# A change to a kernel

A Trainium2 kernel in Tile for eight cores. Each change is traced through the code before it is run; then its result is given, and at the end why.

## The inputs

From the reference program:

~~~python
kernel_name = 'mk_adj_preln_d2_adj_r2_8a7747'
~~~

The reference program's inputs, by name, type and shape, before any split over the cores:

~~~text
x: bfloat16 [1354, 128]
adj: bfloat16 [1354, 1354]
L0_gnn_weight: bfloat16 [128, 128]
L0_gnn_bias: bfloat16 [128]
L1_gnn_Wq: bfloat16 [1024, 128]
L1_gnn_Wk: bfloat16 [1024, 128]
L1_gnn_Wv: bfloat16 [1024, 128]
L1_gnn_Wo: bfloat16 [128, 1024]
~~~

## The kernel

This version passes the check below. Lines that stand in the diff are not repeated here, as marked.

~~~python
import math
import concourse.bass as bass
from concourse import mybir, bass_isa
from concourse.masks import make_identity
BF = mybir.dt.bfloat16
F32 = mybir.dt.float32
AF = mybir.ActivationFunctionType
OP = mybir.AluOpType
AX = mybir.AxisListType
ET = mybir.EngineType
N = 1354
D = 128
H = 8
NT = 11
TAIL = N - 128 * (NT - 1)
HPC = 16
GPC = HPC * N
R = 170
GP = R * 128
QC = 452
AC = 339
ATMAX = 0.5 * math.log(1.996 / 0.004)
SCALE = D ** -0.5
QKLIM = (40.0 / SCALE) ** 2
ADJLIM = 15.0 ** 2
def input_shard_spec():
    return {}
def tsz(t):
    return 128 if t < NT - 1 else TAIL
def kernel(tc, ins, outs):
    nc = tc.nc
    x, adj = ins["x"], ins["adj"]
    W, bias = ins["L0_gnn_weight"], ins["L0_gnn_bias"]
    Wo = ins["L1_gnn_Wo"]
    out = outs[0]
    V_, S_, P_, T_ = nc.vector, nc.scalar, nc.gpsimd, nc.tensor
    pid = nc.sync.partition_id()
    r0 = nc.sync.snap(pid * 169 + (pid // 4), min_val=0, max_val=1184)
    off = nc.sync.snap((pid % 4) * 32, min_val=0, max_val=96)
    import contextlib
    with contextlib.ExitStack() as es:
        cs = es.enter_context(tc.sbuf_pool(name="cs", bufs=1))
        ps = es.enter_context(tc.psum_pool(name="ps", bufs=2))
        dr = es.enter_context(tc.tile_pool(name="dr", bufs=1, space=bass.MemoryType.DRAM))
        es2 = contextlib.ExitStack()
        pr = es2.enter_context(tc.sbuf_pool(name="pr", bufs=1))
        def pS(dtype=F32):
            if dtype is F32:
                return ps.tile([128, 3, 512], F32, name="S", tag="S")
            return ps.tile([128, 3072], BF, name="Sb", tag="S")
        def pA(dtype=F32):
# ... lines 52 to 307 stand in the diff
        x1m = cs.tile([128, 2, D], F32, name="x1m")
        P_.tensor_scalar_mul(x1m[:, 0, :], x1[:, 0, :], mcol[:])
        st2 = cs.tile([128, 2, 6], F32, name="st2")
        mv2 = cs.tile([128, 2, 2], F32, name="mv2")
        h1 = cs.tile([128, 2, D], BF, name="h1")
# ... lines 313 to 321 stand in the diff
        p = pA(BF)
# ... lines 323 to 420 stand in the diff
        def slow_path():
            with tc.For_i(0, HPC, 1) as hd:
# ... lines 423 to 441 stand in the diff
                    for gi in range(3):
                        w_ = QC if gi < 2 else 450
                        T_.matmul(s[0:k, gi, 0:w_], lhsT=qh[:, n * 128:n * 128 + k], rhs=kh[:, gi * QC:gi * QC + w_],
                                  start=True, stop=True)
                    ar = wk.tile([128, 3, QC], BF, name="far", bufs=1)
                    V_.memset(ar[:, 2, 448:452], 0.0)
                    nc.sync.dma_start(out=ar[0:k].rearrange("p a b -> p (a b)")[:, 0:N], in_=adj[n * 128:n * 128 + k, :])
                    sc = wk.tile([128, 3 * QC], F32, name="fsc", bufs=1)
                    for gi in range(3):
                        w_ = QC if gi < 2 else 450
                        V_.scalar_tensor_tensor(sc[0:k, gi * QC:gi * QC + w_], ar[0:k, gi, 0:w_], 2.0 / SCALE,
                                                s[0:k, gi, 0:w_], OP.mult, OP.add)
                    mx = wk.tile([128, 1], F32, name="fmx", bufs=1)
                    V_.reduce_max(mx[0:k], sc[0:k, 0:N], axis=AX.X)
                    V_.tensor_scalar_mul(mx[0:k], mx[0:k], -SCALE)
                    pb = wk.tile([128, N], BF, name="fpb", bufs=1)
                    S_.activation(pb[0:k], sc[0:k, 0:N], AF.Exp, scale=SCALE, bias=mx[0:k])
                    pt_ = wk.tile([128, NT, 128], BF, name="fpt", bufs=1)
                    p = pS(BF)
                    for t in range(NT):
                        m = tsz(t)
                        T_.transpose(p[0:m, t * 128:t * 128 + k], pb[0:k, t * 128:t * 128 + m], ident[0:k, 0:k])
                    for t in range(NT):
                        m = tsz(t)
                        V_.tensor_copy(pt_[0:m, t, 0:k], p[0:m, t * 128:t * 128 + k])
                    a = pS()[:, 0, :]
                    for t in range(NT):
                        m = tsz(t)
                        T_.matmul(a[0:32, 0:k], lhsT=vv[0:m, t, :], rhs=pt_[0:m, t, 0:k], start=(t == 0), stop=(t == NT - 1))
                    ot = wk.tile([9, 128], BF, name="fot", bufs=1)
                    V_.tensor_copy(ot[:, 0:k], a[0:9, 0:k])
                    nc.sync.dma_start(out=dO[9:18, bass.ds(hb + (96 + n * 128), k)], in_=ot[:, 0:k])
        def guard():
            f = nc.values_load(flag[:], min_val=0, max_val=1)
# ... lines 476 to 481 stand in the diff
            n_ = 128 if b == 0 else 42
            fs = nc.sync.value_load(flag[:], min_val=0, max_val=1)
            dv = dO[bass.ds(fs * 9, 9), bass.ds(96 - off, GP)].rearrange("e (r j) -> r e j", j=128)
            oi = wk.tile([128, 9, 128], BF, name=f"oi{b}", bufs=1)
# ... lines 486 to 493 stand in the diff
            rc = wk.tile([128, 128], F32, name=f"rc{b}", bufs=1)
            V_.tensor_scalar_max(rc[:, 0:n_], p[:, 0:n_], 1e-36)
            V_.reciprocal(rc[:, 0:n_], rc[:, 0:n_])
            yield
            p = pA(BF)
            for h in range(H):
                T_.transpose(p[:, h * 128:h * 128 + n_], oi[0:n_, h, :], ident[0:n_, 0:n_])
            oT = wk.tile([128, H, 128], BF, name=f"oT{b}", bufs=1)
            V_.tensor_mul(oT[:, :, 0:n_], p[:].rearrange("p (h r) -> p h r", h=H)[:, :, 0:n_],
                          rc[:, 0:n_].unsqueeze(1).to_broadcast([128, H, n_]))
            yield
            p = pA()
            for h in range(H):
                T_.matmul(p[0:n_, 0:D], lhsT=oT[:, h, 0:n_], rhs=woT[:, h, :], start=(h == 0), stop=(h == H - 1))
            ys = wk.tile([128, D], BF, name=f"ys{b}", bufs=1)
            if b == 1:
                P_.memset(ys[:], 0.0)
            V_.tensor_add(ys[0:n_], p[0:n_, 0:D], x1m[:, 0, :] if b == 0 else x1[0:n_, 1, :])
            ev = wk.tile([128, 8, D], BF, name=f"ev{b}", bufs=1)
            with tc.collective(replica_groups=[list(range(8))], shared_outs=[ev[:]], sems=1) as cc:
                (recv,) = cc.sems
                cc.remote_dma_broadcast_einops(ev[:], ys[:], remote_sem=recv, repeat="R p f -> S p R f")
                cc.wait_inc(recv, 16, acquire=[ev[:]])
            every[b] = ev
            if b == 0:
# ... lines 519 to 537 stand in the diff
        def av(i):
            hd, t = units[i]
            m = tsz(t)
            if t == 0:
                acc[hd] = pA()
# ... lines 543 to 549 stand in the diff
                V_.tensor_copy(ot[:], a[:, 0:AC])
                for c in range(4):
                    ln = AC if c < 3 else N - 3 * AC
# ... lines 553 to 563 stand in the diff
                s = pS()
                for gi in range(3):
                    T_.matmul(s[0:m, gi, 0:QC], lhsT=kT[32 * gi:32 * gi + H, hd, t * 128:t * 128 + m],
                              rhs=qT[32 * gi:32 * gi + H, hd, :], start=True, stop=True, tile_position=(32 * gi, 0))
                pe = wk.tile([128, 3 * QC], BF, name="pe", bufs=3)
                S_.activation(pe[0:m].rearrange("p (a b) -> p a b", b=QC), s[0:m, :, 0:QC], AF.Exp, scale=SCALE)
# ... lines 570 to 579 stand in the diff
                av(i)
        for _ in project(1):
            pass
~~~

## The check

Each version is built for the chip and then run in the instruction-level simulator with its race detector on. The run must end, and the outputs must be finite and agree with the reference within bounds. A version can fail by a data race, a semaphore race, a deadlock, NaN or inf, wrong values, a read of memory that it has not written, or a refusal by the build. The simulator fills memory that was never written with NaN and refuses most reads of bytes that still belong to an earlier tile. Tile gives a tile its slot at its first write; tiles of one tag take their slots in the order in which the code first writes them, while other ready work may be reordered; a deadlock over slots is found when the kernel is built.

## Change 1, to the kernel above

~~~diff
--- before.py
+++ after.py
@@ -52,256 +52,270 @@
             if dtype is F32:
                 return ps.tile([128, 512], F32, name="A", tag="A")
             return ps.tile([128, 1024], BF, name="Ab", tag="A")
-        xs = pr.tile([128, NT, D], BF, name="xs")
-        V_.memset(xs[:, NT - 1, :], 0.0)
-        nc.sync.dma_start(out=xs[:, 0:NT - 1, :], in_=x[0:1280, :].rearrange("(t p) d -> p t d", p=128))
-        nc.sync.dma_start(out=xs[0:TAIL, NT - 1, :], in_=x[1280:N, :])
+        xo = cs.tile([128, 2, D], BF, name="xo")
+        V_.memset(xo[:], 0.0)
         Ws = cs.tile([128, D], BF, name="Ws")
         nc.scalar.dma_start(out=Ws[:], in_=W[:, :])
-        bcol = cs.tile([128, 1], BF, name="bcol")
-        nc.scalar.dma_start(out=bcol[:], in_=bias[:].rearrange("(p o) -> p o", o=1))
         brow = cs.tile([128, D], BF, name="brow")
-        nc.scalar.dma_start(out=brow[:], in_=bias[:].rearrange("(o d) -> o d", o=1).partition_broadcast(128)
-                            if False else bias[:].partition_broadcast(128))
-        xo = cs.tile([128, 2, D], BF, name="xo")
-        V_.memset(xo[:], 0.0)
+        nc.scalar.dma_start(out=brow[:], in_=bias[:].partition_broadcast(128))
+        S_.preload_act_table_set("natural_log_exp_and_others")
+        nc.sync.dma_start(out=xo[:, 0, :], in_=x[bass.ds(r0, 128), :])
+        nc.sync.dma_start(out=xo[0:42, 1, :], in_=x[bass.ds(r0 + 128, 42), :])
         ao = pr.tile([128, 2, N], BF, name="ao")
         nc.sync.dma_start(out=ao[:, 0, :], in_=adj[bass.ds(r0, 128), :])
-        nc.sync.dma_start(out=ao[0:1, 1, :], in_=adj[bass.ds(r0 + 169, 1), :])
-        nc.sync.dma_start(out=ao[1:42, 1, :], in_=adj[bass.ds(r0 + 128, 41), :])
-        nc.sync.dma_start(out=xo[:, 0, :], in_=x[bass.ds(r0, 128), :])
-        nc.sync.dma_start(out=xo[0:1, 1, :], in_=x[bass.ds(r0 + 169, 1), :])
-        nc.sync.dma_start(out=xo[1:42, 1, :], in_=x[bass.ds(r0 + 128, 41), :])
+        nc.sync.dma_start(out=ao[0:42, 1, :], in_=adj[bass.ds(r0 + 128, 42), :])
         ad = pr.tile([128, NT, N], BF, name="ad")
         for k in range(5):
             nc.sync.dma_start(out=ad[:, 2 * k:2 * k + 2, :],
                               in_=adj[256 * k:256 * k + 256, :].rearrange("(t p) m -> p t m", p=128))
         nc.sync.dma_start(out=ad[0:TAIL, NT - 1, :], in_=adj[1280:N, :])
+        ident = cs.tile([128, 128], BF, name="ident")
+        make_identity(nc, ident[:])
+        hp = cs.tile([128, 4], F32, name="hp")
+        P_.memset(hp[:], 0.5)
+        hm = cs.tile([128, 2], F32, name="hm")
+        P_.memset(hm[:], -0.5)
+        xt = cs.tile([128, 2, D + 2], BF, name="xt")
+        P_.memset(xt[:], 0.0)
+        sup = cs.tile([128, 2, D], F32, name="sup")
+        P_.memset(sup[:], 0.0)
         wraw = {}
-        for nm in ("q", "k", "v"):
+        for nm in ("k", "q", "v"):
             w = pr.tile([128, H, D], BF, name="w" + nm)
-            nc.scalar.dma_start(out=w[:], in_=ins["L1_gnn_W" + nm][:, :].rearrange("(j h) d -> j h d", h=H))
+            pat = "(h j) d -> j h d" if nm == "v" else "(j h) d -> j h d"
+            nc.gpsimd.dma_start(out=w[:], in_=ins["L1_gnn_W" + nm][:, :].rearrange(pat, h=H))
             wraw[nm] = w
         wo = cs.tile([128, 128, H], BF, name="wo")
-        nc.scalar.dma_start(out=wo[:], in_=Wo[:, :].rearrange("o (j h) -> o j h", h=H))
-        ident = cs.tile([128, 128], BF, name="ident")
-        make_identity(nc, ident[:])
+        nc.gpsimd.dma_start(out=wo[:], in_=Wo[:, :].rearrange("o (j h) -> o j h", h=H))
         qT = cs.tile([128, HPC, QC], BF, name="qT")
         P_.memset(qT[:, :, 450:452], 0.0)
         kT = cs.tile([128, HPC, N], BF, name="kT")
-        Vt = cs.tile([128, NT, HPC, 32], BF, name="Vt")
-        P_.memset(Vt[:], 0.0)
-        P_.memset(Vt[:, :, :, 8:9], 1.0)
         E = cs.tile([128, NT, 3 * QC], BF, name="E")
         P_.memset(E[:, :, N:], 0.0)
-        fill = cs.tile([18, 128], BF, name="fill")
-        P_.memset(fill[:], 0.0)
         mrow = cs.tile([1, 4], F32, name="mrow")
         P_.memset(mrow[:], 0.0)
         P_.memset(mrow[:, 0:1], 1.0)
+        mcol = cs.tile([128, 1], F32, name="mcol")
+        P_.memset(mcol[:], 1.0)
+        fill = cs.tile([18, 128], BF, name="fill")
+        P_.memset(fill[:], 0.0)
+        bnd = cs.tile([128, 8], F32, name="bnd")
+        P_.memset(bnd[:], 0.0)
+        Vt = cs.tile([128, HPC, NT, 32], BF, name="Vt")
+        P_.memset(Vt[:], 0.0)
+        P_.memset(Vt[:, :, :, 8:9], 1.0)
         dm = dr.tile([4, 1], F32, name="dm")
         nc.gpsimd.dma_start(out=dm[:, :].rearrange("a b -> b a"), in_=mrow[:])
-        mcol = cs.tile([128, 1], F32, name="mcol")
-        P_.memset(mcol[:], 1.0)
-        dq = {nm: dr.tile([H, GP], BF, name="d" + nm) for nm in "qkv"}
+        nc.gpsimd.dma_start(out=mcol[0:1, :], in_=dm[bass.ds(nc.gpsimd.partition_id() % 4, 1), :])
+        dqa = {nm: dr.tile([H, 16384], BF, name="da" + nm) for nm in "qk"}
+        dq = {nm: dr.tile([H, GP], BF, name="d" + nm) for nm in "qk"}
+        dvn = dr.tile([GP, H], BF, name="dvn")
         dO = dr.tile([18, GP + 96], BF, name="dO")
         nc.gpsimd.dma_start(out=dO[:, 0:96], in_=fill[:, 0:96])
         nc.gpsimd.dma_start(out=dO[:, 96 + GPC:GP + 96], in_=fill[:, 0:GP - GPC])
-        nc.sync.dma_start(out=mcol[0:1, :], in_=dm[bass.ds(pid % 4, 1), :])
-        lnb = cs.tile([128, 1], F32, name="lnb")
-        P_.memset(lnb[:], -20.0 * math.log(2.0))
         _c = [0]
-        def col(n=NT):
+        def col(n=2, dt=F32):
             _c[0] += 1
-            return cs.tile([128, n], F32, name=f"c{_c[0]}")
-        st = cs.tile([128, NT, 6], F32, name="st")
-        mv = cs.tile([128, NT, 2], F32, name="mv")
-        for t in range(NT):
-            V_.bn_stats(st[:, t, :], xs[:, t, :])
-            V_.bn_aggr(mv[:, t, :], st[:, t, :])
-        g = pr.tile([128, NT, D], BF, name="g")
-        for t in range(NT):
-            V_.tensor_scalar(g[:, t, :], xs[:, t, :], mv[:, t, 0:1], 0.0, OP.subtract, OP.max)
-        sq = cs.tile([128, NT * 2], F32, name="sq")
-        V_.tensor_scalar_add(sq[:, 0:NT], mv[:, :, 1], 1e-5)
-        gg = pr.tile([128, NT, D], F32, name="gg")
-        V_.tensor_mul(gg[:], g[:], g[:])
-        V_.reduce_sum(sq[:, NT:], gg[:], axis=AX.X)
-        bsq = cs.tile([128, D], F32, name="bsq")
-        bn2 = col(1)
-        V_.tensor_mul(bsq[:], brow[:], brow[:])
-        V_.reduce_sum(bn2[:], bsq[:], axis=AX.X)
-        bnv = col(1)
-        S_.activation(bnv[:], bn2[:], AF.Sqrt)
-        V_.tensor_scalar_max(bnv[:], bnv[:], 1e-15)
-        bth = col(1)
-        S_.activation(bth[:], bnv[:], AF.Tanh)
+            return cs.tile([128, n], dt, name=f"c{_c[0]}")
+        man = es.enter_context(tc.manual_schedule(engines={ET.PE, ET.Activation, ET.DVE}))
+        blocks = ((0, 128), (128, R))
+        junk = cs.tile([128, D], F32, name="junk")
+        junk2 = cs.tile([128, D], F32, name="junk2")
+        st = cs.tile([128, 2, 6], F32, name="st")
+        mv = cs.tile([128, 2, 2], F32, name="mv")
+        g = cs.tile([128, 2, D], BF, name="g")
+        for b in range(2):
+            V_.bn_stats(st[:, b, :], xo[:, b, :])
+        for b in range(2):
+            V_.bn_aggr(mv[:, b, :], st[:, b, :])
+        for b in range(2):
+            V_.tensor_scalar(g[:, b, :], xo[:, b, :], mv[:, b, 0:1], 0.0, OP.subtract, OP.max)
+        ve, rve, sg, xn2 = col(), col(), col(), col()
+        V_.tensor_scalar_add(ve[:], mv[:, :, 1], 1e-5)
+        V_.reciprocal(rve[:], ve[:])
+        pW = pA(BF)
+        T_.transpose(pW[:, 0:128], Ws[:], ident[:])
+        pg = pA(BF)
+        for b in range(2):
+            T_.transpose(pg[:, b * 128:b * 128 + 128], g[:, b, :], ident[:])
+        gT = cs.tile([128, 256], BF, name="gT")
+        V_.tensor_copy(gT[:], pg[:, 0:256])
+        WTx = cs.tile([128, D + 1], BF, name="WTx")
+        S_.activation(WTx[:, 0:128], pW[:, 0:128], AF.Copy)
+        bn2, bnv, bt, b0, b1, bth, bf_, y2, y21 = [col(1) for _ in range(9)]
+        V_.scalar_tensor_tensor(junk2[:], brow[:], 1.0, brow[:], OP.mult, OP.mult, accum_out=bn2[:])
+        P_.tensor_tensor(bnv[:], bn2[:], hp[:, 0:1], OP.pow)
+        P_.tensor_scalar_max(bnv[:], bnv[:], 1e-15)
+        r, xn = col(), col()
+        P_.tensor_tensor(r[:], rve[:], hp[:, 0:2], OP.pow)
+        S_.activation(bt[:], bnv[:], AF.Exp, scale=-2.0)
+        V_.tensor_scalar(b0[:], bt[:], -1.0, 1.0, OP.mult, OP.add)
+        V_.tensor_scalar_add(b1[:], bt[:], 1.0)
+        V_.tensor_tensor(bth[:], b0[:], b1[:], OP.divide)
         V_.tensor_scalar_min(bth[:], bth[:], 0.996)
-        bf_ = col(1)
-        V_.reciprocal(bf_[:], bnv[:])
-        V_.tensor_mul(bf_[:], bf_[:], bth[:])
-        y2 = col(1)
+        V_.tensor_tensor(bf_[:], bth[:], bnv[:], OP.divide)
         V_.tensor_mul(y2[:], bth[:], bth[:])
-        hbc = cs.tile([128, 1], BF, name="hbc")
-        V_.tensor_mul(hbc[:], bcol[:], bf_[:])
         hbr = cs.tile([128, D], F32, name="hbr")
         V_.tensor_scalar_mul(hbr[:], brow[:], bf_[:])
-        WTx = cs.tile([128, D + 1], BF, name="WTx")
-        p = pA(BF)
-        T_.transpose(p[:, 0:128], Ws[:], ident[:])
-        V_.tensor_copy(WTx[:, 0:128], p[:, 0:128])
-        p = pA()
-        T_.matmul(p[:, 0:1], lhsT=Ws[:], rhs=hbc[:], start=True, stop=True)
-        V_.tensor_copy(WTx[:, 128:129], p[:, 0:1])
-        gT = pr.tile([128, NT * 128], BF, name="gT")
-        p = pS(BF)
-        for t in range(NT):
-            T_.transpose(p[:, t * 128:t * 128 + 128], g[:, t, :], ident[:])
-        S_.activation(gT[:, 0:704], p[:, 0:704], AF.Copy)
-        V_.tensor_copy(gT[:, 704:], p[:, 704:1408])
-        Gp = [pS(), pS()]
-        def G(t, a, b):
-            return Gp[t // 6][:, (t % 6) // 2, (t % 2) * 160 + a:(t % 2) * 160 + b]
-        for t in range(NT):
-            T_.matmul(G(t, 0, 129), lhsT=gT[:, t * 128:t * 128 + 128], rhs=WTx[:], start=True, stop=True)
+        V_.tensor_scalar_add(y21[:], y2[:], 1.0)
+        zc = col(1)
+        V_.scalar_tensor_tensor(junk2[:], WTx[:, 0:128], 1.0, hbr[:], OP.mult, OP.mult, accum_out=zc[:])
+        V_.tensor_copy(WTx[:, 128:129], zc[:])
+        for b in range(2):
+            S_.activation(junk[:], g[:, b, :], AF.Square, accum_out=sg[:, b:b + 1])
+        Gp = pA()
+        for b in range(2):
+            T_.matmul(Gp[:, 160 * b:160 * b + 129], lhsT=gT[:, b * 128:b * 128 + 128], rhs=WTx[:], start=True, stop=True)
         gq = col()
-        junk = cs.tile([128, D], F32, name="junk")
-        for t in range(NT):
-            S_.activation(junk[:], G(t, 0, 128), AF.Square, accum_out=gq[:, t:t + 1])
-        dh0 = col()
-        for i, (a, b) in enumerate(((0, 6), (6, 11))):
-            n_ = b - a
-            src = Gp[i][:, :, 0:320].rearrange("p a (b c) -> p a b c", c=160)[:, :, :, 128]
-            if n_ == 6:
-                V_.tensor_copy(dh0[:, 0:6].rearrange("p (a b) -> p a b", b=2), src)
+        for b in range(2):
+            S_.activation(junk[:], Gp[:, 160 * b:160 * b + 128], AF.Square, accum_out=gq[:, b:b + 1])
+        V_.tensor_mul(xn2[:], sg[:], rve[:])
+        V_.tensor_scalar_max(xn2[:], xn2[:], 1e-30)
+        P_.tensor_tensor(xn[:], xn2[:], hp[:, 0:2], OP.pow)
+        mxn2, mxn, imx, dh2, k0, ixn = [col() for _ in range(6)]
+        V_.tensor_mul(mxn2[:], gq[:], rve[:])
+        V_.tensor_scalar_max(mxn2[:], mxn2[:], 1e-30)
+        P_.tensor_tensor(mxn[:], mxn2[:], hp[:, 0:2], OP.pow)
+        def artanh2(src, cap):
+            nd, ln, o = col(4), col(4), col()
+            V_.tensor_scalar(nd[:, 0:2], src, cap, 1.0, OP.min, OP.add)
+            V_.tensor_scalar(nd[:, 2:4], src, cap, 1.0, OP.min, OP.subtract)
+            V_.tensor_scalar_mul(nd[:, 2:4], nd[:, 2:4], -1.0)
+            S_.activation(ln[:], nd[:], AF.Ln)
+            V_.tensor_sub(o[:], ln[:, 0:2], ln[:, 2:4])
+            return o
+        at1 = artanh2(xn[:], 0.99999988)
+        V_.tensor_tensor(k0[:], at1[:], xn[:], OP.divide)
+        s2, tt, t1, t0, al, k1 = [col() for _ in range(6)]
+        V_.tensor_mul(s2[:], mxn[:], k0[:])
+        S_.activation(tt[:], s2[:], AF.Exp, scale=-1.0)
+        V_.reciprocal(imx[:], mxn[:])
+        dsrc = Gp[:, 0:320].rearrange("p (b c) -> p b c", c=160)[:, :, 128]
+        V_.scalar_tensor_tensor(dh2[:], dsrc, 2.0, r[:], OP.mult, OP.mult)
+        V_.tensor_mul(k1[:], imx[:], dh2[:])
+        V_.tensor_scalar(t0[:], tt[:], -1.0, 1.0, OP.mult, OP.add)
+        V_.tensor_scalar_add(t1[:], tt[:], 1.0)
+        V_.tensor_tensor(al[:], t0[:], t1[:], OP.divide)
+        V_.tensor_scalar_min(al[:], al[:], 0.996)
+        xy2, x2, Ap, Q, q_, P1, u_, w_, den, rd, rd2, am = [col() for _ in range(12)]
+        V_.tensor_mul(xy2[:], al[:], k1[:])
+        V_.tensor_mul(x2[:], al[:], al[:])
+        V_.tensor_mul(am[:], al[:], imx[:])
+        V_.tensor_scalar_add(Ap[:], xy2[:], y21[:])
+        V_.tensor_scalar(Q[:], x2[:], -1.0, 1.0, OP.mult, OP.add)
+        V_.scalar_tensor_tensor(q_[:], x2[:], y2[:], xy2[:], OP.mult, OP.add)
+        V_.tensor_mul(P1[:], Ap[:], al[:])
+        V_.tensor_mul(u_[:], Ap[:], xy2[:])
+        V_.tensor_scalar(den[:], q_[:], 1.0, 1e-15, OP.add, OP.max)
+        V_.tensor_mul(P1[:], P1[:], P1[:])
+        V_.scalar_tensor_tensor(w_[:], Q[:], y2[:], u_[:], OP.mult, OP.add)
+        V_.reciprocal(rd[:], den[:])
+        V_.tensor_mul(w_[:], w_[:], Q[:])
+        V_.tensor_mul(rd2[:], rd[:], rd[:])
+        h2, hn, ac, bc, ihn, ra = [col() for _ in range(6)]
+        V_.tensor_add(h2[:], P1[:], w_[:])
+        V_.tensor_mul(h2[:], h2[:], rd2[:])
+        V_.tensor_scalar_max(h2[:], h2[:], 1e-30)
+        P_.tensor_tensor(hn[:], h2[:], hp[:, 0:2], OP.pow)
+        V_.tensor_mul(ac[:], Ap[:], am[:])
+        V_.tensor_mul(rd2[:], r[:], rd[:])
+        V_.tensor_mul(ac[:], ac[:], rd2[:])
+        V_.tensor_mul(bc[:], Q[:], rd[:])
+        V_.tensor_scalar_mul(ac[:], ac[:], 0.5)
+        V_.tensor_scalar_mul(bc[:], bc[:], 0.5)
+        at2_ = artanh2(hn[:], 0.996)
+        V_.reciprocal(ihn[:], hn[:])
+        V_.tensor_mul(ra[:], at2_[:], ihn[:])
+        V_.tensor_mul(ac[:], ac[:], ra[:])
+        V_.tensor_mul(xt[:, :, D], bc[:], ra[:])
+        for b, (c0, c1) in enumerate(blocks):
+            V_.tensor_scalar_mul(xt[0:c1 - c0, b, 0:D], Gp[0:c1 - c0, 160 * b:160 * b + 128], ac[0:c1 - c0, b:b + 1])
+        xe = cs.tile([128, 8, 2 * (D + 2)], BF, name="xe")
+        with tc.collective(replica_groups=[list(range(8))], shared_outs=[xe[:]], sems=1) as cc:
+            (recv,) = cc.sems
+            cc.remote_dma_broadcast_einops(xe[:], xt[:].rearrange("p b f -> p (b f)"), remote_sem=recv,
+                                           repeat="R p f -> S p R f")
+            cc.wait_inc(recv, 16, acquire=[xe[:]])
+        aoT = pr.tile([128, 16, R], BF, name="aoT")
+        for b in range(2):
+            p = pS(BF)
+            pv = p[:].rearrange("p (t c) -> p t c", c=256)
+            kk = (128, 42)[b]
+            for c in range(8):
+                m0 = 169 * c + c // 4 + 128 * b
+                T_.transpose(pv[0:kk, c, 0:128], ao[:, 0, m0:m0 + kk], ident[:])
+                T_.transpose(pv[0:kk, c, 128:R], ao[0:42, 1, m0:m0 + kk], ident[0:42, 0:42])
+            if b == 0:
+                S_.activation(aoT[0:kk, 8 * b:8 * b + 8, :], pv[0:kk, 0:8, 0:R], AF.Copy)
             else:
-                V_.tensor_copy(dh0[:, 6:10].rearrange("p (a b) -> p a b", b=2), src[:, 0:2, :])
-                V_.tensor_copy(dh0[:, 10:11], src[:, 2, 0:1])
-        sr = cs.tile([128, NT * 2], F32, name="sr")
-        S_.activation(sr[:], sq[:], AF.Sqrt)
-        gqr = col()
-        S_.activation(gqr[:], gq[:], AF.Sqrt)
-        r = col()
-        V_.reciprocal(r[:], sr[:, 0:NT])
-        xn = col()
-        V_.tensor_mul(xn[:], sr[:, NT:], r[:])
-        V_.tensor_scalar_max(xn[:], xn[:], 1e-15)
-        mxn = col()
-        V_.tensor_mul(mxn[:], gqr[:], r[:])
-        V_.tensor_scalar_max(mxn[:], mxn[:], 1e-15)
-        imx = col()
-        V_.reciprocal(imx[:], mxn[:])
-        dh = col()
-        V_.tensor_mul(dh[:], dh0[:], r[:])
-        xc = col()
-        V_.tensor_scalar_min(xc[:], xn[:], 0.99999988)
-        def artanh2(dst, src):
-            dn, nu = col(), col()
-            V_.tensor_scalar(dn[:], src, -1.0, 1.0, OP.mult, OP.add)
-            V_.reciprocal(dn[:], dn[:])
-            V_.scalar_tensor_tensor(nu[:], src, 1.0, dn[:], OP.add, OP.mult)
-            S_.activation(dst, nu[:], AF.Ln)
-        at2 = col()
-        artanh2(at2[:], xc[:])
-        ixn = col()
-        V_.reciprocal(ixn[:], xn[:])
-        s2 = col()
-        V_.tensor_mul(s2[:], mxn[:], ixn[:])
-        V_.tensor_mul(s2[:], s2[:], at2[:])
-        tt = col()
-        S_.activation(tt[:], s2[:], AF.Exp, scale=-1.0)
-        t1, al = col(), col()
-        V_.tensor_scalar_add(t1[:], tt[:], 1.0)
-        V_.reciprocal(t1[:], t1[:])
-        V_.tensor_scalar(al[:], tt[:], -1.0, 1.0, OP.mult, OP.add)
-        V_.tensor_mul(al[:], al[:], t1[:])
-        V_.tensor_scalar_min(al[:], al[:], 0.996)
-        am, xy, x2, den, A, B = [col() for _ in range(6)]
-        V_.tensor_mul(am[:], al[:], imx[:])
-        V_.tensor_mul(xy[:], am[:], dh[:])
-        V_.tensor_mul(x2[:], al[:], al[:])
-        e1 = col()
-        V_.tensor_scalar(e1[:], xy[:], 2.0, 1.0, OP.mult, OP.add)
-        V_.scalar_tensor_tensor(den[:], x2[:], y2[:], e1[:], OP.mult, OP.add)
-        V_.tensor_scalar_max(den[:], den[:], 1e-15)
-        V_.reciprocal(den[:], den[:])
-        V_.scalar_tensor_tensor(A[:], e1[:], y2[:], am[:], OP.add, OP.mult)
-        V_.tensor_mul(A[:], A[:], den[:])
-        V_.tensor_scalar(B[:], x2[:], -1.0, 1.0, OP.mult, OP.add)
-        V_.tensor_mul(B[:], B[:], den[:])
-        w1, w2, w3 = col(), col(), col()
-        V_.tensor_mul(w1[:], A[:], mxn[:])
-        V_.tensor_mul(w1[:], w1[:], w1[:])
-        V_.tensor_mul(w2[:], A[:], dh[:])
-        V_.tensor_mul(w3[:], B[:], y2[:].to_broadcast([128, NT]))
-        V_.scalar_tensor_tensor(w3[:], w2[:], 2.0, w3[:], OP.mult, OP.add)
-        V_.tensor_mul(w3[:], w3[:], B[:])
-        V_.tensor_add(w1[:], w1[:], w3[:])
-        V_.tensor_scalar_max(w1[:], w1[:], 1e-30)
-        hn = col()
-        S_.activation(hn[:], w1[:], AF.Ln, scale=float(2.0 ** 40))
-        S_.activation(hn[:], hn[:], AF.Exp, scale=0.5, bias=lnb[:])
-        hc, at, ra = col(), col(), col()
-        V_.tensor_scalar_min(hc[:], hn[:], 0.996)
-        artanh2(at[:], hc[:])
-        V_.reciprocal(ra[:], hn[:])
-        V_.scalar_tensor_tensor(ra[:], at[:], 0.5, ra[:], OP.mult, OP.mult)
-        ac = col()
-        V_.tensor_mul(ac[:], A[:], r[:])
-        V_.tensor_mul(ac[:], ac[:], ra[:])
-        xt = pr.tile([128, NT, D + 1], BF, name="xt")
-        V_.tensor_mul(xt[:, :, D], B[:], ra[:])
-        for t in range(NT):
-            if t % 2:
-                S_.activation(xt[:, t, 0:D], G(t, 0, 128), AF.Copy, scale=ac[:, t:t + 1])
-            else:
-                V_.tensor_scalar_mul(xt[:, t, 0:D], G(t, 0, 128), ac[:, t:t + 1])
-        aoT = pr.tile([128, NT, R], BF, name="aoT")
-        p = pS(BF)
-        pv = p[:].rearrange("p (t c) -> p t c", c=256)
-        for t in range(NT):
+                V_.tensor_copy(aoT[0:kk, 8 * b:8 * b + 8, :], pv[0:kk, 0:8, 0:R])
+        wT = {}
+        def flip(nm):
+            w = pr.tile([128, H * 128], BF, name="wT" + nm)
+            p = pA(BF)
+            for h in range(H):
+                T_.transpose(p[:, h * 128:h * 128 + 128], wraw[nm][:, h, :], ident[:])
+            V_.tensor_copy(w[:], p[:])
+            wT[nm] = w
+        def e_step(t):
             m = tsz(t)
-            T_.transpose(pv[0:m, t, 0:128], ao[:, 0, t * 128:t * 128 + m], ident[:])
-            T_.transpose(pv[0:m, t, 128:R], ao[0:42, 1, t * 128:t * 128 + m], ident[0:42, 0:42])
-        V_.tensor_copy(aoT[:, 0:10, :], pv[:, 0:10, 0:R])
-        V_.tensor_copy(aoT[0:TAIL, 10, :], pv[0:TAIL, 10, 0:R])
-        sp = pS()
-        for b, (c0, c1) in enumerate(((0, 128), (128, R))):
-            for t in range(NT):
-                m = tsz(t)
-                T_.matmul(sp[0:c1 - c0, b, 0:D + 1], lhsT=aoT[0:m, t, c0:c1], rhs=xt[0:m, t, :],
-                          start=(t == 0), stop=(t == NT - 1))
-        sup = cs.tile([128, 2, D], F32, name="sup")
-        P_.memset(sup[:], 0.0)
+            p = pS(BF)
+            for n in range(NT):
+                k = tsz(n)
+                T_.transpose(p[0:m, n * 128:n * 128 + k], ad[0:k, n, t * 128:t * 128 + m], ident[0:k, 0:k])
+            S_.activation(E[0:m, t, 0:N], p[0:m, 0:N], AF.Exp, scale=2.0)
+        for nm in "kqv":
+            flip(nm)
+        e_step(0)
+        e_step(1)
+        e_step(2)
+        pd = pA()
+        def d_step(t):
+            m = tsz(t)
+            for n in range(NT):
+                k = tsz(n)
+                T_.matmul(pd[0:m, 0:m], lhsT=ad[0:k, n, t * 128:t * 128 + m], rhs=ad[0:k, n, t * 128:t * 128 + m],
+                          start=(t == 0 and n == 0), stop=(t == NT - 1 and n == NT - 1), skip_group_check=True)
+        sp = pA()
+        xv = xe[:].rearrange("p c (b f) -> p c b f", b=2)
+        for b, (c0, c1) in enumerate(blocks):
+            i_ = 0
+            for bb in range(2):
+                for c in range(8):
+                    kk = 128 if bb == 0 else (42 if c in (3, 7) else 41)
+                    T_.matmul(sp[0:c1 - c0, 160 * b:160 * b + D + 1], lhsT=aoT[0:kk, 8 * bb + c, c0:c1],
+                              rhs=xv[0:kk, c, bb, 0:D + 1], start=(i_ == 0), stop=(i_ == 15))
+                    i_ += 1
+        spc = col()
         for b, n_ in ((0, 128), (1, 42)):
-            V_.scalar_tensor_tensor(sup[0:n_, b, :], hbr[0:n_, :], sp[0:n_, b, D:D + 1], sp[0:n_, b, 0:D],
+            V_.tensor_copy(spc[0:n_, b:b + 1], sp[0:n_, 160 * b + D:160 * b + D + 1])
+        for b, n_ in ((0, 128), (1, 42)):
+            V_.scalar_tensor_tensor(sup[0:n_, b, :], hbr[0:n_, :], spc[0:n_, b:b + 1], sp[0:n_, 160 * b:160 * b + D],
                                     OP.mult, OP.add)
-        s4 = col(4)
+        s4, n4 = col(4), col(4)
         for b in range(2):
             S_.activation(junk[:], sup[:, b, :], AF.Square, accum_out=s4[:, b:b + 1])
         rsu = cs.tile([128, 2, D], F32, name="rsu")
+        for b in range(2):
+            V_.scalar_tensor_tensor(junk2[:], sup[:, b, :], 0.0, sup[:, b, :], OP.max, OP.mult, accum_out=s4[:, 2 + b:3 + b])
         V_.tensor_scalar_max(rsu[:], sup[:], 0.0)
-        rs2 = cs.tile([128, 2, D], F32, name="rs2")
-        V_.tensor_mul(rs2[:], rsu[:], rsu[:])
-        V_.reduce_sum(s4[:, 2:4], rs2[:], axis=AX.X)
-        n4 = col(4)
-        hp = cs.tile([128, 4], F32, name="hp")
-        P_.memset(hp[:, 0:2], 0.5)
-        P_.memset(hp[:, 2:4], 0.5)
-        hm = cs.tile([128, 2], F32, name="hm")
-        P_.memset(hm[:], -0.5)
-        P_.tensor_scalar_max(n4[:], s4[:], 1e-30)
-        P_.tensor_tensor(n4[:], n4[:], hp[:], OP.pow)
-        f2, n2, c2, tq = col(2), col(2), col(2), col(2)
-        i4 = col(4)
-        V_.reciprocal(i4[:, 0:2], n4[:, 0:2])
-        V_.scalar_tensor_tensor(f2[:], n4[:, 0:2], ATMAX, i4[:, 0:2], OP.min, OP.mult)
+        V_.tensor_scalar_max(s4[:], s4[:], 1e-30)
+        P_.tensor_tensor(n4[:], s4[:], hp[:], OP.pow)
+        e_step(3)
+        for t in range(5):
+            d_step(t)
+        f2, n2, c2, tq, u0, u1, i4 = [col() for _ in range(7)]
+        V_.reciprocal(i4[:], n4[:, 0:2])
+        V_.scalar_tensor_tensor(f2[:], n4[:, 0:2], ATMAX, i4[:], OP.min, OP.mult)
         V_.tensor_mul(n2[:], f2[:], n4[:, 2:4])
         V_.tensor_scalar_max(n2[:], n2[:], 1e-15)
-        S_.activation(tq[:], n2[:], AF.Tanh)
+        S_.activation(tq[:], n2[:], AF.Exp, scale=-2.0)
         V_.reciprocal(c2[:], n2[:])
-        V_.scalar_tensor_tensor(c2[:], tq[:], 0.996, c2[:], OP.min, OP.mult)
         V_.tensor_mul(c2[:], c2[:], f2[:])
+        V_.tensor_scalar(u0[:], tq[:], -1.0, 1.0, OP.mult, OP.add)
+        V_.tensor_scalar_add(u1[:], tq[:], 1.0)
+        V_.tensor_tensor(u0[:], u0[:], u1[:], OP.divide)
+        V_.scalar_tensor_tensor(c2[:], u0[:], 0.996, c2[:], OP.min, OP.mult)
         x1 = cs.tile([128, 2, D], F32, name="x1")
         for b in range(2):
             V_.scalar_tensor_tensor(x1[:, b, :], rsu[:, b, :], c2[:, b:b + 1], xo[:, b, :], OP.mult, OP.add)
@@ -313,9 +327,11 @@
         rst = col(2)
         for b in range(2):
             V_.bn_stats(st2[:, b, :], x1[:, b, :])
+        for b in range(2):
             V_.bn_aggr(mv2[:, b, :], st2[:, b, :])
         P_.tensor_scalar_add(rst[:], mv2[:, :, 1], 1e-5)
         P_.tensor_tensor(rst[:], rst[:], hm[:], OP.pow)
+        e_step(4)
         for b in range(2):
             V_.tensor_scalar(h1[:, b, :], x1[:, b, :], mv2[:, b, 0:1], rst[:, b:b + 1], OP.subtract, OP.mult)
         h1T = cs.tile([128, R], BF, name="h1T")
@@ -323,98 +339,91 @@
         T_.transpose(p[:, 0:128], h1[:, 0, :], ident[:])
         T_.transpose(p[:, 128:R], h1[0:42, 1, :], ident[0:42, 0:42])
         V_.tensor_scalar_max(h1T[:], p[:, 0:R], 0.0)
-        wT = {}
-        for nm in "qkv":
-            w = pr.tile([128, H * 128], BF, name="wT" + nm)
+        gsq = []
+        def qkv(nm, b, on_act):
+            c0, c1 = blocks[b]
+            n_ = c1 - c0
+            p = pS()
+            for hf in range(2):
+                T_.matmul(p[0:n_, hf, :], lhsT=h1T[:, c0:c1], rhs=wT[nm][:, hf * 512:hf * 512 + 512],
+                          start=True, stop=True)
+            sb = pr.tile([128, H, 128], BF, name="qkvsb", bufs=6)
+            src = p[0:n_, 0:2, :].rearrange("p a b -> p (a b)")
+            dst = sb[0:n_, :, :].rearrange("p a b -> p (a b)")
+            if on_act:
+                S_.activation(dst, src, AF.Copy)
+            else:
+                V_.tensor_copy(dst, src)
+            if nm == "v":
+                nc.sync.dma_start(out=dvn[c0 * 128:c1 * 128, :].rearrange("(r j) h -> r (j h)", j=128), in_=dst)
+                return
+            if b == 0:
+                nc.sync.dma_start(out=dqa[nm][:, :].rearrange("h (r j) -> r h j", j=128), in_=sb[:])
+            nc.gpsimd.dma_start(out=dq[nm][:, :].rearrange("h (r j) -> r h j", j=128)[c0:c1], in_=sb[0:n_])
+            sqt = pr.tile([128, H, 128], BF, name="sqt", bufs=4)
+            P_.tensor_mul(sqt[0:n_], sb[0:n_], sb[0:n_])
+            gsq.append((n_, sqt))
+        def load_heads(d0, d1):
+            src = dqa if d1 <= 12 else dq
+            n_ = d1 - d0
+            hv = {nm: src[nm][:, bass.ds(off + d0 * N, n_ * N)].rearrange("h (D n) -> h D n", n=N) for nm in "qk"}
+            for gi in range(3):
+                nc.sync.dma_start(out=kT[32 * gi:32 * gi + H, d0:d1, :], in_=hv["k"])
+            for gi in range(3):
+                w_ = QC if gi < 2 else 450
+                nc.sync.dma_start(out=qT[32 * gi:32 * gi + H, d0:d1, 0:w_], in_=hv["q"][:, :, gi * QC:gi * QC + w_])
+        def load_v(hd):
+            for t0_, n_ in ((0, 1280), (1280, TAIL)):
+                src = dvn[bass.ds(off + (hd * N + t0_), n_), :]
+                if t0_ == 0:
+                    nc.sync.dma_start(out=Vt[:, hd, 0:10, 0:H], in_=src.rearrange("(t m) h -> m t h", m=128))
+                else:
+                    nc.sync.dma_start(out=Vt[0:TAIL, hd, 10, 0:H], in_=src)
+        qkv("k", 0, True)
+        qkv("q", 0, False)
+        load_heads(0, 2)
+        qkv("v", 0, True)
+        qkv("v", 1, False)
+        load_v(0)
+        e_step(5)
+        qkv("k", 1, False)
+        e_step(6)
+        qkv("q", 1, False)
+        load_heads(2, 12)
+        for t in range(7, NT):
+            e_step(t)
+        for t in range(5, NT):
+            d_step(t)
+        dg = cs.tile([128, 128], F32, name="dg")
+        V_.tensor_mul(dg[:], pd[:, 0:128], ident[:])
+        V_.reduce_sum(bnd[:, 4:5], dg[:], axis=AX.X)
+        load_v(1)
+        load_heads(12, 16)
+        woT = cs.tile([128, H, D], BF, name="woT")
+        def flip_wo():
             p = pA(BF)
             for h in range(H):
-                T_.transpose(p[:, h * 128:h * 128 + 128], wraw[nm][:, h, :], ident[:])
-            V_.tensor_copy(w[:], p[:])
-            wT[nm] = w
-        woT = cs.tile([128, H, D], BF, name="woT")
-        p = pA(BF)
-        for h in range(H):
-            T_.transpose(p[:, h * 128:h * 128 + 128], wo[:, :, h], ident[:])
-        V_.tensor_copy(woT[:].rearrange("p a b -> p (a b)"), p[:])
-        i_ = 0
-        gsq = []
-        for nm in "kqv":
-            for b, (c0, c1) in enumerate(((0, 128), (128, R))):
-                n_ = c1 - c0
-                p = pS()
-                for hf in range(2):
-                    T_.matmul(p[0:n_, hf, :], lhsT=h1T[:, c0:c1], rhs=wT[nm][:, hf * 512:hf * 512 + 512],
-                              start=True, stop=True)
-                sb = pr.tile([128, H, 128], BF, name="qkvsb", bufs=6)
-                src = p[0:n_, 0:2, :].rearrange("p a b -> p (a b)")
-                dst = sb[0:n_, :, :].rearrange("p a b -> p (a b)")
-                if i_ % 2 == 0:
-                    S_.activation(dst, src, AF.Copy)
-                else:
-                    V_.tensor_copy(dst, src)
-                i_ += 1
-                if nm != "v":
-                    sqt = pr.tile([128, H, 128], BF, name="sqt", bufs=2)
-                    P_.tensor_mul(sqt[0:n_], sb[0:n_], sb[0:n_])
-                    gsq.append((nm, n_, sqt))
-                dv = dq[nm][:, :].rearrange("h (r j) -> r h j", j=128)
-                if b == 0:
-                    nc.sync.dma_start(out=dv[0:128], in_=sb[:])
-                else:
-                    nc.sync.dma_start(out=dv[169:170], in_=sb[0:1])
-                    nc.sync.dma_start(out=dv[128:169], in_=sb[1:42])
-        for t in range(NT):
-            m = tsz(t)
-            p = pS(BF)
-            for n in range(NT):
-                k = tsz(n)
-                T_.transpose(p[0:m, n * 128:n * 128 + k], ad[0:k, n, t * 128:t * 128 + m], ident[0:k, 0:k])
-            S_.activation(E[0:m, t, 0:N], p[0:m, 0:N], AF.Exp, scale=2.0)
-        bnd = cs.tile([128, 8], F32, name="bnd")
-        P_.memset(bnd[:], 0.0)
-        for i, (nm, n_, sqt) in enumerate(gsq):
+                T_.transpose(p[:, h * 128:h * 128 + 128], wo[:, :, h], ident[:])
+            V_.tensor_copy(woT[:].rearrange("p a b -> p (a b)"), p[:])
+        flag = cs.tile([1, 1], mybir.dt.int32, name="flag")
+        def bound_qk(i):
+            n_, sqt = gsq[i]
             p = pA()
             for h in range(H):
                 T_.matmul(p[0:n_, 0:128], lhsT=ident[0:n_, 0:n_], rhs=sqt[0:n_, h, :], start=(h == 0), stop=(h == H - 1))
             V_.reduce_max(bnd[0:n_, i:i + 1], p[0:n_, 0:128], axis=AX.X)
-        p = pA()
-        for t in range(NT):
-            m = tsz(t)
-            for n in range(NT):
-                k = tsz(n)
-                T_.matmul(p[0:m, 0:m], lhsT=ad[0:k, n, t * 128:t * 128 + m], rhs=ad[0:k, n, t * 128:t * 128 + m],
-                          start=(t == 0 and n == 0), stop=(t == NT - 1 and n == NT - 1), skip_group_check=True)
-        dg = cs.tile([128, 128], F32, name="dg")
-        V_.tensor_mul(dg[:], p[:, 0:128], ident[:])
-        V_.reduce_sum(bnd[:, 4:5], dg[:], axis=AX.X)
-        bal = cs.tile([128, 8], F32, name="bal")
-        P_.partition_all_reduce(bal[:], bnd[:], channels=128, reduce_op=bass_isa.ReduceOp.max)
-        b3 = cs.tile([1, 4], F32, name="b3")
-        flag = cs.tile([1, 1], mybir.dt.int32, name="flag")
-        V_.tensor_tensor(b3[:, 0:1], bal[0:1, 0:1], bal[0:1, 1:2], OP.max)
-        V_.tensor_tensor(b3[:, 1:2], bal[0:1, 2:3], bal[0:1, 3:4], OP.max)
-        V_.tensor_mul(b3[:, 0:1], b3[:, 0:1], b3[:, 1:2])
-        V_.tensor_single_scalar(b3[:, 0:1], b3[:, 0:1], QKLIM, OP.is_ge)
-        V_.tensor_single_scalar(b3[:, 1:2], bal[0:1, 4:5], ADJLIM, OP.is_ge)
-        V_.tensor_tensor(flag[:], b3[:, 0:1], b3[:, 1:2], OP.max)
-        def heads(nm):
-            return dq[nm][:, bass.ds(off, GPC)].rearrange("h (D n) -> h D n", n=N)
-        for (d0, d1) in ((0, 4), (4, 16)):
-            for gi in range(3):
-                nc.sync.dma_start(out=kT[32 * gi:32 * gi + H, d0:d1, :], in_=heads("k")[:, d0:d1, :])
-                w_ = QC if gi < 2 else 450
-                nc.sync.dma_start(out=qT[32 * gi:32 * gi + H, d0:d1, 0:w_],
-                                  in_=heads("q")[:, d0:d1, gi * QC:gi * QC + w_])
-        vT = pr.tile([128, N], BF, name="vT")
-        for h in range(H):
-            nc.sync.dma_start(out=vT[16 * h:16 * h + 16, :], in_=heads("v")[h, :, :])
-        p = pS(BF)
-        for t in range(NT):
-            m = tsz(t)
-            T_.transpose(p[0:m, t * 128:t * 128 + 128], vT[:, t * 128:t * 128 + m], ident[:])
-        pv = p[:, 0:NT * 128].rearrange("p (t h e) -> p t e h", t=NT, e=HPC)
-        V_.tensor_copy(Vt[:, 0:10, :, 0:H], pv[:, 0:10])
-        V_.tensor_copy(Vt[0:TAIL, 10, :, 0:H], pv[0:TAIL, 10])
+        def bound_flag():
+            bal = cs.tile([128, 8], F32, name="bal")
+            P_.partition_all_reduce(bal[:], bnd[:], channels=128, reduce_op=bass_isa.ReduceOp.max)
+            yield
+            b3 = cs.tile([1, 4], F32, name="b3")
+            V_.tensor_tensor(b3[:, 0:1], bal[0:1, 0:1], bal[0:1, 2:3], OP.max)
+            V_.tensor_tensor(b3[:, 1:2], bal[0:1, 1:2], bal[0:1, 3:4], OP.max)
+            V_.tensor_mul(b3[:, 0:1], b3[:, 0:1], b3[:, 1:2])
+            V_.tensor_single_scalar(b3[:, 0:1], b3[:, 0:1], QKLIM, OP.is_ge)
+            V_.tensor_single_scalar(b3[:, 1:2], bal[0:1, 4:5], ADJLIM, OP.is_ge)
+            V_.tensor_tensor(flag[:], b3[:, 0:1], b3[:, 1:2], OP.max)
+            yield
         es2.close()
         wk = es.enter_context(tc.sbuf_pool(name="wk", bufs=3, reuse_waits="tile"))
         fl = {}
@@ -423,19 +432,13 @@
                 hb = hd * N
                 qh = wk.tile([H, N], BF, name="fq", bufs=1)
                 kh = wk.tile([H, N], BF, name="fk", bufs=1)
-                vh = wk.tile([H, N], BF, name="fv", bufs=1)
-                for t_, nm in ((qh, "q"), (kh, "k"), (vh, "v")):
+                for t_, nm in ((qh, "q"), (kh, "k")):
                     nc.sync.dma_start(out=t_[:], in_=dq[nm][:, bass.ds(off + hb, N)])
                 vv = wk.tile([128, NT, 32], BF, name="fvv", bufs=1)
                 V_.memset(vv[:], 0.0)
                 V_.memset(vv[:, :, 8:9], 1.0)
-                p = pS(BF)
-                for t in range(NT):
-                    m = tsz(t)
-                    T_.transpose(p[0:m, 8 * t:8 * t + 8], vh[:, t * 128:t * 128 + m], ident[0:H, 0:H])
-                for t in range(NT):
-                    m = tsz(t)
-                    V_.tensor_copy(vv[0:m, t, 0:8], p[0:m, 8 * t:8 * t + 8])
+                nc.sync.dma_start(out=vv[:, 0:10, 0:H], in_=dvn[bass.ds(off + hb, 1280), :].rearrange("(t m) h -> m t h", m=128))
+                nc.sync.dma_start(out=vv[0:TAIL, 10, 0:H], in_=dvn[bass.ds(off + hb + 1280, TAIL), :])
                 for n in range(NT):
                     k = tsz(n)
                     s = pS()
@@ -476,6 +479,8 @@
             with tc.If(f > 0):
                 slow_path()
         every = {}
+        badd = wk.tile([64, 8, D], BF, name="badd", bufs=1)
+        P_.memset(badd[:], 0.0)
         base = [out[0:676, :].rearrange("(c r) d -> r c d", r=169),
                 out[677:1353, :].rearrange("(c r) d -> r c d", r=169)]
         def project(b):
@@ -486,8 +491,7 @@
             if b == 0:
                 nc.sync.dma_start(out=oi[:], in_=dv[0:128])
             else:
-                nc.sync.dma_start(out=oi[0:1], in_=dv[169:170])
-                nc.sync.dma_start(out=oi[1:42], in_=dv[128:169])
+                nc.sync.dma_start(out=oi[0:42], in_=dv[128:170])
             yield
             p = pA(BF)
             T_.transpose(p[:, 0:n_], oi[0:n_, 8, :], ident[0:n_, 0:n_])
@@ -519,19 +523,15 @@
                 for hf in range(2):
                     nc.sync.dma_start(out=base[hf][1:128], in_=ev[1:128, 4 * hf:4 * hf + 4, :])
                     nc.sync.dma_start(out=base[hf][0:1, 0:1], in_=ev[0:1, 4 * hf:4 * hf + 1, :])
+                    nc.gpsimd.dma_start(out=badd[41:42, 4 * hf:4 * hf + 3, :], in_=ev[0:1, 4 * hf + 1:4 * hf + 4, :])
             else:
-                nc.sync.dma_start(out=base[0][128:169], in_=ev[1:42, 0:4, :])
-                nc.scalar.dma_start(out=base[1][128:169], in_=ev[1:42, 4:8, :])
-                bd = wk.tile([1, 8, D], BF, name="bd", bufs=1)
-                V_.tensor_copy(bd[:], ev[0:1, :, :])
-                V_.tensor_add(bd[:, 0:3, :], ev[0:1, 0:3, :], every[0][0:1, 1:4, :])
-                V_.tensor_add(bd[:, 4:7, :], ev[0:1, 4:7, :], every[0][0:1, 5:8, :])
+                o1 = wk.tile([42, 8, D], BF, name="o1", bufs=1)
+                V_.tensor_add(o1[:], ev[0:42], badd[0:42])
                 for hf, eng in ((0, nc.sync), (1, nc.scalar)):
-                    b0 = 169 + 677 * hf
-                    eng.dma_start(out=out[b0 - 169:b0 + 508, :].rearrange("(c r) d -> r c d", r=169)[0:1, 1:4]
-                                  if False else out[b0:b0 + 3 * 169, :].rearrange("(c r) d -> r c d", r=169)[0:1],
-                                  in_=bd[:, 4 * hf:4 * hf + 3, :])
-                    eng.dma_start(out=out[b0 + 507:b0 + 508, :], in_=bd[:, 4 * hf + 3, :])
+                    b0 = 128 + 677 * hf
+                    eng.dma_start(out=out[b0:b0 + 3 * 169, :].rearrange("(c r) d -> r c d", r=169)[0:42],
+                                  in_=o1[:, 4 * hf:4 * hf + 3, :])
+                    eng.dma_start(out=out[b0 + 507:b0 + 549, :], in_=o1[:, 4 * hf + 3, :])
             yield
         units = [(hd, t) for hd in range(HPC) for t in range(NT)]
         ptile, acc = {}, {}
@@ -543,7 +543,7 @@
             a = acc[hd]
             pt = ptile.pop(i)
             for c in range(4):
-                T_.matmul(a[32 * c:32 * c + 32, 0:AC], lhsT=Vt[0:m, t, hd, :], rhs=pt[0:m, AC * c:AC * c + AC],
+                T_.matmul(a[32 * c:32 * c + 32, 0:AC], lhsT=Vt[0:m, hd, t, :], rhs=pt[0:m, AC * c:AC * c + AC],
                           start=(t == 0), stop=(t == NT - 1), skip_group_check=True, tile_position=(0, 32 * c))
             if t == NT - 1:
                 ot = wk.tile([128, AC], BF, name="ot", bufs=3)
@@ -553,11 +553,12 @@
                     i0 = 96 + N * hd + AC * c
                     (nc.sync, nc.gpsimd)[c % 2].dma_start(out=dO[0:9, i0:i0 + ln], in_=ot[32 * c:32 * c + 9, 0:ln])
                 acc.pop(hd)
-        with tc.manual_schedule(engines={ET.PE, ET.Activation, ET.DVE}):
+        if True:
             LAG = 2
             g0 = project(0)
             step = lambda: next(g0)
             nop = lambda: None
+            bf = bound_flag()
             pj = [step, nop, nop, nop, step, nop, step, nop, step]
             for i, (hd, t) in enumerate(units):
                 m = tsz(t)
@@ -570,10 +571,18 @@
                 pt = wk.tile([128, 3 * QC], BF, name="pt", bufs=4)
                 V_.tensor_mul(pt[0:m], pe[0:m], E[0:m, t, :])
                 ptile[i] = pt
+                if t == 0 and hd + 2 < HPC:
+                    load_v(hd + 2)
+                if t == 3 and hd < 4:
+                    bound_qk(hd)
+                if t == 3 and hd in (4, 5):
+                    next(bf)
+                if t == 3 and hd == 6:
+                    guard()
+                if t == 3 and hd == 8:
+                    flip_wo()
                 if i >= LAG:
                     av(i - LAG)
-                if i == 3 * NT:
-                    guard()
                 if i >= 14 * NT + 4 and pj:
                     pj.pop(0)()
             for i in range(len(units) - LAG, len(units)):
~~~

### Trace

1. Hunks in order.
   - Inputs: `xs` goes. `xo` and `ao` are loaded as rows r0..r0+169 in natural order. Wq, Wk, Wv and Wo move to the gpsimd queue.
   - DRAM: `dvn`, `dqa`, `dq` for q and k. `Vt` becomes [128, HPC, NT, 32].
   - `manual_schedule` starts early. The statistics chain becomes per-core on [128,2] columns, with `xt` broadcast into `xe`.
   - `aoT` has 16 blocks. `e_step`/`d_step` are spread out, with tags S (2 slots of 3 banks) and A (2 slots of 1 bank).
   - `qkv`, `load_heads` and `load_v` replace the bulk loads. `bound_qk`, `bound_flag` and `flip_wo` run inside the unit loop, after `es2.close()`.
   - The slow path reads V from `dvn`. The output uses `badd` and `o1`.

2. Row ranges. r0 = 169c + c//4, so core 7 starts at 1184 and 1184+170 = 1354 = N. Transposes use `m0 = 169 * c + c // 4 + 128 * b`; c=7, b=1 gives 1312, and 1312+42 = 1354, in bounds. Cores 0-2 and 4-6 share row 169 with the next core; cores 3 and 7 own theirs. `kk = 128 if bb == 0 else (42 if c in (3, 7) else 41)` counts 6·169 + 2·170 = 1354 rows, each once. `aoT` is written to 42 partitions for b=1 and read on 41 or 42: all written.

3. Does the broadcast carry unwritten bytes? `P_.memset(xt[:], 0.0)` covers all 260 columns; DVE then writes 0:D and column D. Block 1 rows 42.. come from zeroed `xo`: g=0, `xn2` is clamped to 1e-30, at1=0, s2=0, tt=1, al=0, den=1. All finite. `xe` [128,8,260] matches `"R p f -> S p R f"`, and reads are acquired after `wait_inc(recv, 16`. Closed.

4. Is the algebra unchanged? `k1`=2·dh/mxn, so `xy2`=2·al·dh/mxn, the old 2·xy. `Ap`=1+y2+xy2, the old e1+y2. `P1`=(Ap·al)² and `w_`=(Q·y2+Ap·xy2)·Q; times rd² this equals the old (A·mxn)²+(2·A·dh+B·y2)·B. The 0.5 moves into `ac` and `bc`. `artanh2` takes Ln(1+min) minus Ln(1-min), with smallest argument about 1.2e-7, positive. The exp forms equal tanh. `rd2` is reused only after `h2` takes it. `zc` sums W[o,i]·hb[o] over o along the free dim, matching the old matmul. The Trainium skill does not say what reduction `accum_out` on `scalar_tensor_tensor` applies; a sum is what the formulas need.

5. PSUM groups. `Gp` holds two single-matmul groups in one bank, at columns 0:129 and 160:289. The PSUM page of the Trainium skill says a start clears bits over the bank and leaves data, so the first group's finished values survive. `sp` finishes b=0 (i_=15) before b=1 starts. `pd` is alone in its bank and starts only at t=0, n=0, with m=128 covering later m=74. The updates of `sup` take their scalar from `spc` in SBUF, so only one input is PSUM. No GpSimd operand is PSUM.

6. Slots of A under fixed PE/ACT/DVE order: pW, pg, Gp (after the ACT copy frees pW), flip k, then flips q and v (after `xt` frees Gp), `sp`, `pd`, then h1T's tile. `pd` is created before `sp` but first written after it, in `d_step(0)`. While `pd` waits for `dg`, h1T's tile takes the slot freed by `sup`; `pd` ends before the loop. In the loop acc[hd] lives from unit 11hd+2 to 11hd+12. At t=3 the previous acc was already copied at t=1, so `bound_qk` or `flip_wo` gets the other slot. S tiles are each evacuated by an earlier instruction before the second next one is written. No cycle.

7. Is Q/K/V indexing right? For v, `"(h j) d -> j h d"` makes columns natural features o=8j+h, and `"(r j) h -> r (j h)"` stores at flat r·128+j, component h. `load_v` reads flat off+hd·N+t·128+m; the last row is 96+15·1354+1354 = 21760 = GP. `dqa` serves heads to 12: 96+12·1354 = 16344 ≤ 16384. `load_heads(12, 16)` uses full `dq`. `Vt` is zeroed with 1.0 at column 8 before the DMAs, and `av` reads `Vt[0:m, hd, t, :]` in the new layout. `load_v(hd + 2)` is traced before units of that head.

8. `bound_qk` reads `sqt`, a `pr` tile, after `es2.close()`. Can `wk` take those bytes, or wait on them in a cycle? `sqt` has bufs=4 for four tiles, so the slots do not recycle. Tile makes a release depend on all accessors, so an overlapping wk tile would wait for the PE read at units 3, 14, 25, 36. The dangerous tiles are those written before unit 36: `badd` 2048, `pe` 3·2712, `pt` 4·2712, `ot` 3·678, about 23 KB in all.
   In `pr`, `sqt` is the last tag: ao 5416, ad 29788, raw weights 6144, aoT 5440, wT 6144, qkvsb 12288 put it near 65 KB. The remaining printed wk tiles (slow path about 20 KB, both projections about 14 KB, o1 2 KB) bring wk to about 60 KB. With tags laid in creation order nothing overlaps. Any overlap of a guard or project tile comes at unit 69 or later, after the reads. `reuse_waits="tile"` makes the wait per tile rather than per pool. Whether the builder objects to reading a tile of a closed pool cannot be settled from the printed lines; it is the open risk.

9. The flag. gsq order is k0, q0, k1, q1, so max(0,2) is k and max(1,3) is q. Bounds run at hd 0..3, the all-reduce at hd 4, the flag at hd 5, `guard()` at hd 6 (unit 69). The slow path's printed psum tiles are from S, and s of unit 69 has been read by Exp. `dvn` rows reach 21760 at most there too.

10. Output. `o1` row 41 adds `badd[41]`, which is ev0 row 0 of cores c+1, and zero for cores 3 and 7. Rows are 128+677hf+169c+0..41; the last block is 1312..1353. Row 0 of cores 1-3 and 5-7 is written only by `o1`. `badd` was zeroed for all 42 rows read. `mcol` still masks the doubled residual.

11. Space. About 116 KB in cs plus 73 KB in pr stays under the 208 KB limit by far more than 5 KB.

12. Weighing: indices, slots, algebra and initialisation close. The riskiest new access is `sqt` in `bound_qk` after the pool's close; it is held by the release depending on all accessors and by early wk tiles lying far below it. The forecast is a pass, with a remaining chance of a slot deadlock or refusal there.

Verdict before the run: it passes the check (chance of passing: 66 in 100).

### Result

The version deadlocked.

~~~text
concourse.bass_interp.DeadlockException: Deadlock detected!
Tile S_859 (needed by I-860, InstMatmult from kernel.py::567) is waiting for a slot of tag 'S' (without tag= or offset=, a tile's tag is its name) of pool 'ps' (bufs=2); all of that tag's slots are held by S_841, S_851.
If the tiles on a line above must be live at the same time, raise bufs= for their tag or give some of them another tag.
Core 0, ins I-835, BassTilePoolBoundary (release boundary of pool pr) from kernel.py::427 deadlocked waiting for instruction I-881, InstMatmult from kernel.py::413 to complete in instruction I-835
Core 0, ins I-835, BassTilePoolBoundary (release boundary of pool pr) from kernel.py::427 deadlocked waiting for instruction I-1032, InstMatmult from kernel.py::413 to complete in instruction I-835
Core 0, ins I-835, BassTilePoolBoundary (release boundary of pool pr) from kernels/tile_own
~~~

## Trying a fix

Step 8 saw the late read but missed the cycle. Tile S_859 (I-860, line 567) waits for a slot held by S_841 and S_851, the scores of units 0 and 1. Their Exp writes `pe`, a `wk` tile over bytes likely given up by `pr`, so it waits for I-835, the boundary at `es2.close()` (line 427). I-835 waits for I-881 and I-1032 at line 413, the `bound_qk` matmuls that read `sqt`. These stand at unit 3 and later, behind I-860 in the fixed PE order. Change 1 set this off by moving the bounds into the loop with `sqt` still in `pr`. The boundary waits as a whole, wherever `sqt` lies. `sqt` has to outlive `pr`; `cs` does that and keeps the bounds in the loop. `flip_wo` already reads from `cs`. The message is cut.

~~~diff
--- before.py
+++ after.py
@@ -361,5 +361,5 @@
                 nc.sync.dma_start(out=dqa[nm][:, :].rearrange("h (r j) -> r h j", j=128), in_=sb[:])
             nc.gpsimd.dma_start(out=dq[nm][:, :].rearrange("h (r j) -> r h j", j=128)[c0:c1], in_=sb[0:n_])
-            sqt = pr.tile([128, H, 128], BF, name="sqt", bufs=4)
+            sqt = cs.tile([128, H, 128], BF, name="sqt", bufs=4)
             P_.tensor_mul(sqt[0:n_], sb[0:n_], sb[0:n_])
             gsq.append((n_, sqt))
~~~

With `sqt` in `cs`, the printed readers of `pr` tiles all stand before `es2.close()`, so I-835 no longer depends on the unit loop and the first Exp can free its S slot. The cost is 8 KB more in `cs`: about 124 KB beside the larger of `pr` and `wk`, near 65 KB, under 208 KB. Four buffers serve four tiles. The remaining risk is a second fault hidden by the deadlock, in the new numerics, the flag or the broadcast. Chance of passing: 80 in 100.

The patched version stopped with an error in the simulator.

~~~text
concourse.bass_interp.WorkerFailure: Worker process crashed during simulation: 1 (exit code 1), 2 (exit code 1), 3 (exit code 1), 4 (exit code 1), 5 (exit code 1), 6 (exit code 1), 7 (exit code 1), 8 (exit code 1)
Worker 1 raised NotImplementedError: DVE TensorTensor wait:S[DVE_88]>=13 out=[dt.float32@c10_210_set:[[1, 128], [1, 1]]] in=[dt.float32@c8_208_set:[[1, 128], [1, 1]], dt.float32@c9_209_set:[[1, 128], [1, 1]]] op=AluOpType.divide  update:S[DVE_88]++1 layer=timed_kernel: divide has no VectorE implementation on trn2 (neuron-cc rejects it); use GpSimd
(The other workers' errors are in this exception's `raised`, and on stderr.)
~~~

### A second try, on top of the first

The deadlock is gone: the run now reaches the simulator, which shows a fault the deadlock had hidden. Worker 1 names a DVE TensorTensor with `divide`, output `c10_210_set`, inputs `c8_208_set` and `c9_209_set`, and says VectorE has no such operation on trn2. Four `col()` calls come first, then the nine of the `bn2` line, so `b0` is column 8, `b1` column 9 and `bth` column 10: the line is `V_.tensor_tensor(bth[:], b0[:], b1[:], OP.divide)`. Change 1 introduced it, and the same slip stands for `bf_`, `k0`, `al` and `u0`. Each quotient needs a form that VectorE has. The kernel already uses `reciprocal` followed by a multiply, which keeps the chain in its fixed DVE order; GpSimd, which the message offers, would move it to another engine.

~~~diff
--- before.py
+++ after.py
@@ -152,7 +152,9 @@
         V_.tensor_scalar(b0[:], bt[:], -1.0, 1.0, OP.mult, OP.add)
         V_.tensor_scalar_add(b1[:], bt[:], 1.0)
-        V_.tensor_tensor(bth[:], b0[:], b1[:], OP.divide)
+        V_.reciprocal(b1[:], b1[:])
+        V_.tensor_mul(bth[:], b0[:], b1[:])
         V_.tensor_scalar_min(bth[:], bth[:], 0.996)
-        V_.tensor_tensor(bf_[:], bth[:], bnv[:], OP.divide)
+        V_.reciprocal(bf_[:], bnv[:])
+        V_.tensor_mul(bf_[:], bf_[:], bth[:])
         V_.tensor_mul(y2[:], bth[:], bth[:])
         hbr = cs.tile([128, D], F32, name="hbr")
@@ -186,5 +188,6 @@
             return o
         at1 = artanh2(xn[:], 0.99999988)
-        V_.tensor_tensor(k0[:], at1[:], xn[:], OP.divide)
+        V_.reciprocal(ixn[:], xn[:])
+        V_.tensor_mul(k0[:], at1[:], ixn[:])
         s2, tt, t1, t0, al, k1 = [col() for _ in range(6)]
         V_.tensor_mul(s2[:], mxn[:], k0[:])
@@ -196,5 +199,6 @@
         V_.tensor_scalar(t0[:], tt[:], -1.0, 1.0, OP.mult, OP.add)
         V_.tensor_scalar_add(t1[:], tt[:], 1.0)
-        V_.tensor_tensor(al[:], t0[:], t1[:], OP.divide)
+        V_.reciprocal(t1[:], t1[:])
+        V_.tensor_mul(al[:], t0[:], t1[:])
         V_.tensor_scalar_min(al[:], al[:], 0.996)
         xy2, x2, Ap, Q, q_, P1, u_, w_, den, rd, rd2, am = [col() for _ in range(12)]
@@ -315,5 +319,6 @@
         V_.tensor_scalar(u0[:], tq[:], -1.0, 1.0, OP.mult, OP.add)
         V_.tensor_scalar_add(u1[:], tq[:], 1.0)
-        V_.tensor_tensor(u0[:], u0[:], u1[:], OP.divide)
+        V_.reciprocal(u1[:], u1[:])
+        V_.tensor_mul(u0[:], u0[:], u1[:])
         V_.scalar_tensor_tensor(c2[:], u0[:], 0.996, c2[:], OP.min, OP.mult)
         x1 = cs.tile([128, 2, D], F32, name="x1")
~~~

No printed VectorE divide remains. `b1`, `t1` and `u1` are overwritten only after their last other reader, and `ixn` was allocated but unused, so no tile is added. Denominators are at least 1 or clamped near 1e-15, so every reciprocal stays finite, and the values differ only by rounding. Another unsupported form, a later race or wrong value could still show, since the simulator stopped early in the chain. Chance of passing: 77 in 100.

The patched version passed the check.

The pass shows that no deadlock or other refusal remains for the check's inputs; the patched version was not run on a chip. The patch cures both faults for the check. It gives up 8 KB of `cs` and turns each divide into two VectorE instructions. Of the five divides the message named one, and no run tested the other four alone. Closing `pr` after the last `bound_qk` would keep it beside `wk`: by the trace's figures 116 KB, 73 KB and 60 KB together pass the 208 KB limit. The cut message does not print the wait of the first Exp for I-835. That link is inferred, and the end of the deadlock once `sqt` alone was moved agrees with it.

## Why change 1 failed

The rule comes from the first message: a pool's release boundary waits for every accessor of the pool's tiles, wherever they stand in the code. Before the change the bound matmuls stood before `es2.close()`, so the boundary depended on nothing later.

The second rule comes from the second message: VectorE on trn2 has no `divide`. The kernel before the change formed `bf_`, `al` and the quotient by `xn` with `V_.reciprocal` and a multiply, and took `bth` and `tq` from `AF.Tanh`, so it needed no divide.

On a chip. The build stops while the instructions are being ordered, so no program exists and nothing reaches a chip.

The trace in hindsight. Step 8 left the pool close as its open risk. It assumed that only a `wk` tile whose bytes overlap `sqt` would wait, from an unproved layout in creation order and from reading `reuse_waits="tile"` as removing any wait on the pool as a whole. Its figures for `pr` up to `sqt` add up (65220 bytes), but that sum did not decide the case.

Step 6 had said that S tiles "are each evacuated by an earlier instruction" and "No cycle". It did not ask what that Exp writes: `pe`, from `wk`. The printed order sufficed to expose the danger. Step 12 repeated the false closure.

Step 4 compared the formulas and said "The exp forms equal tanh", which holds, without asking whether VectorE has each operation. No step named the divides, which the deadlock hid. The patched version's pass agrees with step 4's algebra.

To carry over. When work is moved past a pool's close, list each tile of that pool it still reads: the release boundary can wait for those reads. With manual order, check that no earlier instruction on the reader's engine needs a tile of the pool opened next, either itself or through a slot that only a writer of such a tile can free. When formulas are rewritten, check that the engine has each operation as well as that the algebra agrees.
